# A change to a kernel

A Trainium2 kernel in raw Bass. Each change is traced through the code before it is run; then its result is given, and at the end why.

## The inputs

From the reference program:

~~~python
kernel_name = 'mk_flamingo_gated_d4_seqx_r8_309f21'
~~~

The reference program's inputs, by name, type and shape:

~~~text
x: float32 [2, 512, 128]
ctx_1024: float32 [2, 77, 128]
mask_Bx1xSxS2_if1: int32 [2, 1, 512, 77]
g_xattn: float32 [4]
g_ffn: float32 [4]
L0_xattn_w_sim: float32 [384]
L0_xattn_b_sim: float32 [1]
L0_xattn_W_qv: float32 [512, 128]
L0_xattn_b_qv: float32 [128]
L0_ffn_w1_shared: float32 [128, 512]
L0_ffn_w2_shared: float32 [512, 128]
L0_ffn_w1_routed: float32 [8, 128, 512]
L0_ffn_w2_routed: float32 [8, 512, 128]
L0_ffn_w_router: float32 [128, 8]
L1_xattn_Wq: float32 [128, 1024]
L1_xattn_Wk: float32 [128, 1024]
L1_xattn_Wv: float32 [128, 1024]
L1_xattn_Wo: float32 [1024, 128]
L1_ffn_w1: float32 [512, 128]
L1_ffn_b1: float32 [512]
L1_ffn_w2: float32 [128, 512]
L1_ffn_b2: float32 [128]
L2_xattn_Wq: float32 [128, 128]
L2_xattn_Wk: float32 [128, 128]
L2_xattn_Wv: float32 [128, 128]
L2_xattn_Wo: float32 [128, 128]
L2_xattn_bo: float32 [128]
L2_ffn_w_gate: float32 [512, 128]
L2_ffn_w_up: float32 [512, 128]
L2_ffn_w_down: float32 [128, 512]
L3_xattn_Wq: float32 [128, 128]
L3_xattn_bq: float32 [128]
L3_xattn_Wk: float32 [128, 128]
L3_xattn_bk: float32 [128]
L3_xattn_Wv: float32 [128, 128]
L3_xattn_bv: float32 [128]
L3_ffn_Wr: float32 [128, 8]
L3_ffn_br: float32 [8]
L3_ffn_W1: float32 [8, 128, 512]
L3_ffn_b1: float32 [8, 512]
L3_ffn_W2: float32 [8, 512, 128]
L3_ffn_b2: float32 [8, 128]
~~~

## The kernel

This version passes the check below. Parts that the changes do not touch are left out, as marked.

~~~python
from contextlib import ExitStack
import numpy as np
import concourse.bass as bass
from concourse import mybir
ALU = mybir.AluOpType
ACT = mybir.ActivationFunctionType
F32 = mybir.dt.float32
BF16 = mybir.dt.bfloat16
F32R = mybir.dt.float32r
I32 = mybir.dt.int32
U32 = mybir.dt.uint32
AX = mybir.AxisListType.X
RMAX = bass.bass_isa.ReduceOp.max
RADD = bass.bass_isa.ReduceOp.add
P = 128
B, SEQ, D = 2, 512, 128
TB = SEQ // P
T = B * TB
R = 77
E = 8
FF = 512
C = FF // P
H = 16
HR = H * R
CH = -(-HR // P)
HB = 512 // R
HEADS = [(h, min(h + HB, H)) for h in range(0, H, HB)]
DH1, DH2 = 64, D // H
# ... lines 29 to 34 left out
HALVES = [(h, min(h + 3, half + H // 2)) for half in (0, H // 2) for h in range(half, half + H // 2, 3)]
TCH = [(c, min(c + 4, CH)) for c in range(0, CH, 4)]
EPS = 1e-5
# ... lines 38 to 44 stand in the diff
        self.use = {k: (i % len(banks), i // len(banks)) for i, k in enumerate(keys)}
        assert len(self.use) == len(keys)
    def bank(self, key):
        return self.banks[self.use[key][0]]
    def full(self, key):
        return self.full_sems[self.use[key][0]]
    def free(self, key):
        return self.free_sems[self.use[key][0]]
# ... lines 53 to 56 left out
    def filled(self, key):
        return self.full(key), self.use[key][1] + 1
    def freed(self, key):
        return self.free(key), self.use[key][1] + 1
def bank_keys():
# ... lines 62 to 91 left out
    for layer in ("L1x", "L2x"):
        t += [("lnT", layer, b) for b in range(B)]
        for n in range(T):
            if layer == "L2x" and n < B:
# ... lines 96 to 122 stand in the diff
    with ctx:
        def sb(name, shape, dt=F32):
# ... lines 125 to 141 left out
        wo1 = sb("wo1", [P, H * DH1 // P, D])
# ... lines 143 to 146 left out
        w2x = sb("w2x", [P, 4, D])
# ... lines 148 to 151 left out
        wr3 = sb("wr3", [P, E])
        br3 = sb("br3", [1, E])
        b1_3 = sb("b1_3", [P, E, C])
        ident = sb("ident", [P, P])
        identb = sb("identb", [P, P], BF16)
        ones = sb("ones", [P, P])
        iota8 = sb("iota8", [P, E])
        iotaj = sb("iotaj", [P, NB])
        before = sb("before", [P, P], BF16)
        onesb = sb("onesb", [P, P], BF16)
        headmask = sb("headmask", [P, H])
        magic = sb("magic", [P, 1])
        G = sb("G", [P, 8])
# ... lines 165 to 167 left out
        m1 = sb("m1", [P, B, HR])
        n1 = sb("n1", [P, B, CH, D])
# ... lines 170 to 173 left out
        m3 = sb("m3", [P, B * R])
        cb3 = sb("cb3_row", [1, B * R])
        v3 = sb("v3", [R, B, D])
# ... lines 177 to 179 left out
        guq = sb("guq", [P, 2, FF], BF16)
        dq = sb("dq", [P, C, D], BF16)
        wstat = sb("wstat", [P, 8])
        wall = sb("wall", [P, 8])
        wsc = sb("wsc", [P, 20])
# ... lines 185 to 189 left out
        lnT = sb("lnT", [P, T, P])
        lnTf = lnT[:, :, :].rearrange("p t n -> p (t n)")
        att_all = sb("att_all", [P, B * TB * (R + P)])
        att = att_all[:, 0:B * TB * R].rearrange("p (b t r) -> p b t r", b=B, t=TB)
        attT = att_all[0:R, B * TB * R:].rearrange("r (b n) -> r b n", b=B)
# ... lines 195 to 215 left out
        hT = sb("hT", [P, 2, C, TB * P])
        acc = sb("acc", [P, B, TB, D])
        pmax = sb("pmax", [P, 4, H])
        psums = sb("psums", [P, 4, 2, H])
        xqb = sb("xqb", [P, T, D], BF16)
        xqT = sb("xqT", [P, T * P], BF16)
        hmax = sb("hmax", [P, B * C + 2])
        hall = sb("hall", [P, 2])
        tsc = sb("tsc", [P, 8, T])
        gub = sb("gub", [P, 2, FF], BF16)
        sum3 = sb("sum3", [P, B])
# ... lines 227 to 229 left out
        b1s = sb("b1s", [P, B, C])
        pr = sb("pr", [P, 3, HR])
# ... lines 232 to 239 stand in the diff
        b2s = wb0[0:1, :, :]
        mask = att_all[:, 0:B * TB * R].rearrange("p (n r) -> p n r", r=R).bitcast(I32)
        cw1 = hqT[0:R, 0, 0:B * D].rearrange("r (b d) -> r b d", b=B)
        q2T = hqT
        o2T = hqT
        w1s = prodT
        w2s = acc[:, :, :, :].rearrange("p b t d -> p b (t d)")
# ... lines 247 to 260 left out
        pr4 = [pr[:, 0, :], pr[:, 1, :], pr[:, 2, :], att_all[:, 0:HR]]
# ... lines 262 to 266 left out
        banks = [ctx.enter_context(nc.psum_tensor(f"bank{i}", [P, 512], F32)) for i in range(8)]
# ... lines 268 to 271 left out
        S = ring("S", banks[0:4], s_keys)
        TR = ring("T", banks[4:6], t_keys)
        O = ring("O", banks[6:8], o_keys)
# ... lines 275 to 279 left out
        def loaded(name):
            return ld_sem[name], 16 * DMAS[name]
# ... lines 282 to 302 left out
        ln_ready = sem("ln_ready")
        var_ready = sem("var_ready")
        rstd_ready = sem("rstd_ready")
        xq_ready = sem("xq_ready")
        att_exp = sem("att_exp")
        att_ready = sem("att_ready")
# ... lines 309 to 315 left out
        p_exp = sem("p_exp")
        p_recip = sem("p_recip")
# ... lines 318 to 323 left out
        tscale_ready = sem("tscale_ready")
        gscale_ready = sem("gscale_ready")
        gq_ready = sem("gq_ready")
        gub_ready = sem("gub_ready")
        pick_ready = sem("pick_ready")
        biased = sem("biased")
# ... lines 330 to 338 stand in the diff
            if n % TB == TB - 1:
                return O.filled((layer, n // TB))
            g = T * (layer == "L2x") + n
            return pT_used, g + 1 - g // TB
# ... lines 343 to 412 left out
        def _(pool):
# ... lines 414 to 426 left out
            pool.affine_select(out=ident[:, :], in_=ident[:, :], compare_op=ALU.not_equal, fill=1.0,
                               base=0, pattern=[[-1, P]], channel_multiplier=1).then_inc(const_ready, 1)
            pool.affine_select(out=headmask[:, :], in_=headmask[:, :], compare_op=ALU.is_ge, fill=0.0,
                               base=0, pattern=[[-DH2, H]], channel_multiplier=1).then_inc(pool_step, 1)
            pool.wait_ge(pool_step, 4)
            pool.affine_select(out=headmask[:, :], in_=headmask[:, :], compare_op=ALU.is_ge, fill=0.0,
                               base=DH2 - 1, pattern=[[DH2, H]], channel_multiplier=-1).then_inc(const_ready, 1)
            pool.wait_ge(const_ready, 2)
            pool.tensor_copy(identb[:, :], ident[:, :]).then_inc(const_ready, 1)
            pool.iota(iotaj[:, :], pattern=[[1, NB]], base=0, channel_multiplier=0,
                      allow_small_or_imprecise_dtypes=True).then_inc(const_ready, 1)
            pool.memset(onesb[:, :], 1.0).then_inc(pool_step, 1)
# ... lines 439 to 446 stand in the diff
            inverse_root("L0x")
            pool.memset(xs[:, :, :], 0.0).then_inc(pool_step, 1)
            pool.wait_ge(pool_step, 6)
            pool.iota(xs[:, :, D:W].bitcast(I32), pattern=[[P, NB], [0, W - D]], base=K2 * T * P,
# ... lines 451 to 454 left out
            def add_bias(layer, bias, gate):
# ... lines 456 to 460 left out
                for b in range(B):
                    rows = x[:, b * TB:b * TB + TB, :]
                    pool.wait_ge(*ln_done(layer, b))
                    pool.tensor_tensor(rows, rows, bias[:, :].unsqueeze(1).to_broadcast([P, TB, D]),
                                       ALU.add).then_inc(biased, 1)
            def weight_totals():
                pool.wait_ge(wstat_ready, 1)
                pool.partition_all_reduce(wall[:, 0:2], wstat[:, 0:2], P, RMAX)
# ... lines 469 to 474 stand in the diff
                                       ALU.mult).then_inc(p_ready, 1)
            pool.wait_ge(*loaded("l0x"))
            add_bias("L0x", bqv0, 0)
# ... lines 478 to 500 left out
            pool.wait_ge(*loaded("l2x"))
# ... lines 502 to 509 stand in the diff
                act.wait_ge(*ring_.filled(key))
                act.activation(dst, src, ACT.Copy).then_inc(ring_.free(key), 1)
            def copy_chunks(key, dst, c0, c1):
                bank = TR.bank(key)
                act.wait_ge(*TR.filled(key))
                full = min(c1, HR // P)
                ins = act.activation(dst[:, c0:full, :],
                                     bank[:, 0:(full - c0) * P].rearrange("p (c k) -> p c k", k=P), ACT.Copy)
                if full < c1:
                    ins = act.activation(dst[0:HR - full * P, full, :],
                                         bank[0:HR - full * P, (full - c0) * P:(full - c0 + 1) * P], ACT.Copy)
                ins.then_inc(TR.free(key), 1)
            def transposed(layer, b):
                copy_out(TR, ("lnT", layer, b), lnTf[:, b * SEQ:b * SEQ + SEQ], TR.bank(("lnT", layer, b))[:, :])
            def quantised(layer, b):
                copy_out(TR, ("xqT", layer, b), xqT[:, b * SEQ:b * SEQ + SEQ],
                         TR.bank(("xqT", layer, b))[:, :].bitcast(BF16)[:, 0:SEQ])
# ... lines 527 to 594 left out
            for j in range(NB):
# ... lines 596 to 598 left out
                act.wait_ge(*S.filled(key))
                if j >= 3:
                    act.wait_ge(*O.filled(("dn", j - 3)))
                act.activation(hb[:, j % 3, :, :], S.bank(key)[:, :].rearrange("p (c k) -> p c k", c=C),
# ... lines 603 to 633 stand in the diff
            for b in range(B):
                for c in range(C):
                    key = ("h1", b, c)
# ... lines 637 to 682 stand in the diff
                if ring_.reused(key):
                    pe.wait_ge(*ring_.freed_before(key))
                return ring_.bank(key)
            def transpose_rows(layer, b, rows=ln):
                key = ("lnT", layer, b)
                bank = acquire(TR, key)
                pe.wait_ge(*ln_done(layer, b))
                for t in range(TB):
                    ins = pe.transpose(bank[:, t * P:t * P + P], rows[:, b * TB + t, 0:D], ident[:, :])
                ins.then_inc(TR.full(key), 1)
            def transpose_quantised(layer, b):
                key = ("xqT", layer, b)
                bank = acquire(TR, key)[:, :].bitcast(BF16)
                pe.wait_ge(xq_ready, B * (layer == "L2f") + b + 1)
                for t in range(TB):
                    ins = pe.transpose(bank[:, t * P:t * P + P], xqb[:, b * TB + t, :], identb[:, :])
                ins.then_inc(TR.full(key), 1)
# ... lines 700 to 879 left out
            def attention(layer):
# ... lines 881 to 894 left out
                def weighted(n):
# ... lines 896 to 898 left out
                    pe.wait_ge(*TR.freed(("pT", layer, n, len(TCH) - 1)))
                    for c in range(CH):
                        k = min(P, HR - c * P)
                        w, v = prT[0:k, n % 2, c, :], (n1 if layer == "L1x" else v2)[0:k, n // TB, c, :]
# ... lines 903 to 915 stand in the diff
                    pe.matmul(bank[:, :], w2x[:, 0, :], lnTf[:, b * SEQ:b * SEQ + SEQ],
                              start=True, stop=True).then_inc(S.full(("q2", b)), 1)
                if layer == "L2x":
# ... lines 919 to 921 left out
                    pe.wait_ge(*S.freed(("q2", 0)))
# ... lines 923 to 929 left out
                else:
                    pe.wait_ge(*lnT_done("L1x", 1))
                scores(1)
                scores(2)
                for n in range(T):
                    pe.wait_ge(p_ready, T * (layer == "L2x") + n + 1)
                    for i, (c0, c1) in enumerate(TCH):
                        if i == len(TCH) - 1:
# ... lines 938 to 952 stand in the diff
            pe.wait_ge(wq_ready, 1)
            for b in range(B):
                pe.wait_ge(*TR.freed(("xqT", "L1f", b)))
                for c in range(C):
                    bank = acquire(S, ("h1", b, c))
                    pe.matmul(bank[:, :], fw1q[:, c * P:c * P + P], xqT[:, b * SEQ:b * SEQ + SEQ],
                              start=True, stop=True).then_inc(S.full(("h1", b, c)), 1)
            for b in range(B):
                bank = acquire(O, ("L1f", b))
                pe.wait_ge(hq_ready, b + 1)
                for t in range(TB):
                    n = b * TB + t
                    for c in range(C):
                        ins = pe.matmul(bank[:, t * D:t * D + D], hqb[:, c, n * P:n * P + P], fw2q[:, c, :],
# ... lines 967 to 1048 stand in the diff
            def step(ins):
                steps[0] += 1
                ins.then_inc(dve_step, 1)
                dve.wait_ge(dve_step, steps[0])
# ... lines 1053 to 1071 left out
            def bc(v, n):
                return v.unsqueeze(2).to_broadcast([P, v.shape[1], n])
# ... lines 1074 to 1084 left out
            def head_blocks():
                dve.wait_ge(*S.freed("kv2"))
                dve.wait_ge(const_ready, 6)
                for b in range(B):
                    m = headmask[:, :].unsqueeze(2).to_broadcast([P, H, R])
                    def blocks(w):
                        return kv2T[:, w, b * R:b * R + R].unsqueeze(1).to_broadcast([P, H, R])
# ... lines 1092 to 1103 stand in the diff
                dve.tensor_tensor(att[:, b, :, :], att[:, b, :, :], bc(asum[:, b, :], R), ALU.mult).then_inc(att_ready, 1)
            for b in range(B):
                softmax_in(("sim", b), b)
                dve.tensor_reduce(bat[:, b, 0:1], amax[:, b, :], AX, ALU.max).then_inc(bmax_ready, 1)
# ... lines 1108 to 1217 left out
            for j in range(NB):
# ... lines 1219 to 1221 left out
                dve.wait_ge(*O.filled(key))
                dve.tensor_copy(ysb[:, j % 4, :], O.bank(key)[:, 0:D]).then_inc(O.free(key), 1)
                if j == 2:
                    weight_stats()
                if j == 8:
                    weight_quantise()
# ... lines 1228 to 1264 stand in the diff
            step(dve.reciprocal(wsc[:, 8:9], wsc[:, 3:4]))
            for b in range(B):
# ... lines 1267 to 1269 left out
                dve.tensor_scalar(xqb[:, b * TB:b * TB + TB, :], q, MAGIC, None, ALU.subtract).then_inc(xq_ready, 1)
# ... lines 1271 to 1296 left out
            def finish_l2x(b):
                ts = slice(b * TB, b * TB + TB)
                dve.wait_ge(biased, B + 1 + b + 2)
                update(("o2", b), b, 2)
                normalise("L2f", b)
                dve.wait_ge(*ln_done("L2f", b))
                step(dve.tensor_reduce(tsc[:, 0, ts], ln[:, ts, :], AX, ALU.max, apply_absolute_value=True))
                step(dve.tensor_scalar(tsc[:, 0, ts], tsc[:, 0, ts], 1e-5, 1.0 / QP, ALU.max, ALU.mult))
                step(dve.reciprocal(tsc[:, 1, ts], tsc[:, 0, ts]))
                for t in range(TB):
                    n = b * TB + t
                    ins = dve.tensor_scalar(qtmp[:, b, t, :], ln[:, n, :], tsc[:, 1, n:n + 1], MAGIC, ALU.mult, ALU.add)
                step(ins)
# ... lines 1310 to 1359 stand in the diff
                                         ALU.add).then_inc(S.free(key), 1)
                dve.wait_ge(*S.freed(key))
                step(dve.max(top3[:, b, :], sc3[:, b, :]))
                step(dve.max_index(top3i[:, b, :], top3[:, b, :], sc3[:, b, :]))
                e = dve.value_load(top3i[0:1, b, 0:1], min_val=0, max_val=E - 1)
                dve.tensor_copy(w1s[:, b, :], ex_flat[:, bass.ds(e * (2 * FF), FF)])
# ... lines 1366 to 1376 stand in the diff
    f = {k: np.asarray(v) for k, v in i.items()}
# ... lines 1378 to 1414 left out
~~~

## The check

Each version is built for the chip and then run in the instruction-level simulator with its race detector on. The run must end, and the outputs must be finite and agree with the reference within bounds. A version can fail by a data race, a semaphore race, a deadlock, NaN or inf, wrong values, a read of memory that it has not written, or a refusal by the build. The simulator fills memory that was never written with NaN and refuses most reads of bytes that still belong to an earlier tile.

## Change 1, to the kernel above

~~~diff
--- before.py
+++ after.py
@@ -38,7 +38,8 @@
 MAGIC = 1.5 * 2.0 ** 23
 MASKED = -(2.0 ** 100)
 QP = 127.0
-LAYERS = ["L0x", "L0f", "L1x", "L1f", "L2x", "L2f", "L3x", "L3f"]
+LAYERS = ["L0x", "L0f", "L1x", "L1f", "L2x", "L2f"]
+LN = [(layer, b) for layer in LAYERS for b in range(B)] + [("L3x", 0), ("L3f", 0), ("L3x", 1), ("L3f", 1)]
 class Ring:
     def __init__(self, banks, full, free, keys):
         self.banks, self.full_sems, self.free_sems = banks, full, free
@@ -96,27 +97,27 @@
                 s.append(("q2", n))
             s += [(layer, n, i) for i in range(len(HEADS))]
         for n in range(T):
+            if layer == "L2x" and n == T - 1:
+                t.append(("xqT", "L2f", 0))
             t += [("pT", layer, n, i) for i in range(len(TCH))]
             if n % TB == 0:
                 o.append((layer, n // TB))
-            if n % TB == TB - 1 and layer == "L2x":
-                o.append(("o2", n // TB))
+            if n == TB - 1 and layer == "L2x":
+                o.append(("o2", 0))
         if layer == "L1x":
             t += [("xqT", "L1f", b) for b in range(B)]
             s += [("h1", b, c) for b in range(B) for c in range(C)]
             o += [("L1f", b) for b in range(B)]
-    t += [("xqT", "L2f", b) for b in range(B)]
-    s += [(w, n) for n in range(T) for w in ("gate", "up")]
-    t += [("guT", n) for n in range(T)]
-    o += [("L2f", b) for b in range(B)]
-    t += [("lnT", "L3x", b) for b in range(B)]
-    s += [("s3", b) for b in range(B)]
-    t += [("aT3", b) for b in range(B)]
-    o += [("L3x", b) for b in range(B)]
-    t += [("lnT", "L3f", b) for b in range(B)]
-    s += [("pick", b) for b in range(B)]
-    s += [("h3", b, c) for b in range(B) for c in range(C)]
-    o += [("L3f", b) for b in range(B)]
+    o += [("L2f", 0), ("o2", 1), ("L3x", 0), ("L2f", 1), ("L3f", 0), ("L3x", 1), ("L3f", 1)]
+    s += [(w, n) for n in range(TB + 2) for w in ("gate", "up")]
+    s += [("s3", 0)]
+    s += [(w, n) for n in range(TB + 2, T) for w in ("gate", "up")]
+    s += [("pick", 0), ("s3", 1)] + [("h3", 0, c) for c in range(C)]
+    s += [("pick", 1)] + [("h3", 1, c) for c in range(C)]
+    t += [("guT", n) for n in range(TB)]
+    t += [("xqT", "L2f", 1), ("lnT", "L3x", 0), ("guT", TB), ("guT", TB + 1), ("aT3", 0)]
+    t += [("guT", n) for n in range(TB + 2, T)]
+    t += [("lnT", "L3f", 0), ("lnT", "L3x", 1), ("aT3", 1), ("lnT", "L3f", 1)]
     return s, t, o
 def program(nc, a, out):
     ctx = ExitStack()
@@ -232,8 +233,12 @@
         prT = sb("prT", [P, 2, CH, P])
         kv1T = hT[:, :, :, :].rearrange("p n c k -> p (n c k)")[:, 0:2 * NK1 * B * R].rearrange(
             "p (w c r) -> p w c r", w=2, c=NK1)
-        silu = pr[:, :, 0:FF]
-        guf = prT[:, :, 0:C, :].rearrange("p n c k -> p n (c k)")
+        n1f = n1[:, :, :, :].rearrange("p b c d -> p (b c d)")
+        silu = n1f[:, 0:2 * FF].rearrange("p (n k) -> p n k", n=2)
+        guf = n1f[:, 2 * FF:4 * FF].rearrange("p (n k) -> p n k", n=2)
+        att3 = m1[:, :, :].rearrange("p b n -> p (b n)")[:, E * D:E * D + B * TB * R].rearrange(
+            "p (b t r) -> p b t r", b=B, t=TB)
+        attT3 = wo1[0:R, :, :].rearrange("r c d -> r (c d)").rearrange("r (b n) -> r b n", b=B)
         hqb = wkv1[:, :, :].rearrange("p w n -> p (w n)").bitcast(BF16).rearrange("p (c n) -> p c n", c=C)
         guT = hqb[:, :, :].rearrange("p c n -> p (c n)").rearrange("p (t c k) -> p t c k", t=T, c=C)
         qtmp = wqT1[:, :, :].rearrange("p (b t) d -> p b t d", b=B)
@@ -330,9 +335,9 @@
         x_final = sem("x_final")
         stored = sem("stored")
         def ln_done(layer, b):
-            return ln_ready, 2 * LAYERS.index(layer) + b + 1
+            return ln_ready, LN.index((layer, b)) + 1
         def var_done(layer, b):
-            return var_ready, 2 * LAYERS.index(layer) + b + 1
+            return var_ready, LN.index((layer, b)) + 1
         def lnT_done(layer, b):
             return TR.freed(("lnT", layer, b))
         def pT_read(layer, n):
@@ -439,8 +444,8 @@
             pool.wait_ge(pool_step, 5)
             pool.affine_select(out=before[:, :], in_=onesb[:, :], compare_op=ALU.is_ge, fill=0.0,
                                base=-1, pattern=[[1, P]], channel_multiplier=-1).then_inc(const_ready, 1)
-            def inverse_root(layer):
-                for b in range(B):
+            def inverse_root(layer, bs=range(B)):
+                for b in bs:
                     pool.wait_ge(*var_done(layer, b))
                     pool.tensor_tensor(rstd[:, b * TB:b * TB + TB], var[:, b, :], minus_half[:, :],
                                        ALU.pow).then_inc(rstd_ready, 1)
@@ -469,6 +474,8 @@
                 pool.partition_all_reduce(wall[:, 2:5], wstat[:, 2:5], P, RADD).then_inc(wall_ready, 1)
             def normalise(layer):
                 for n in range(T):
+                    if layer == "L2x" and n == T - 1:
+                        inverse_root("L2f", [0])
                     pool.wait_ge(p_recip, T * (layer == "L2x") + n + 1)
                     v = pr4[n % 4].rearrange("p (h r) -> p h r", h=H)
                     pool.tensor_tensor(v, v, psums[:, n % 4, 1, :].unsqueeze(2).to_broadcast([P, H, R]),
@@ -502,8 +509,10 @@
             inverse_root("L2x")
             add_bias("L2x", bo2, 2)
             normalise("L2x")
-            for layer in ("L2f", "L3x", "L3f"):
-                inverse_root(layer)
+            inverse_root("L2f", [1])
+            for b in range(B):
+                inverse_root("L3x", [b])
+                inverse_root("L3f", [b])
         @block.scalar
         def _(act):
             def copy_out(ring_, key, dst, src):
@@ -603,31 +612,26 @@
                                ACT.Silu).then_inc(S.free(key), 1)
             shared(1)
             transposed("L1x", 0)
-            def attention(layer, scale):
-                base = T * (layer == "L2x")
-                def exps(n):
-                    act.wait_ge(*S.freed((layer, n, len(HEADS) - 1)))
-                    act.activation(pr4[n % 4], pr4[n % 4], ACT.Exp, scale=scale).then_inc(p_exp, 1)
-                if layer == "L2x":
-                    for b in range(B):
-                        transposed("L2x", b)
-                        copy_out(S, ("q2", b), q2T[:, b, :], S.bank(("q2", b))[:, :])
-                exps(0)
-                for n in range(T):
-                    if n >= 2:
-                        act.wait_ge(*pT_read(layer, n - 2))
-                    for i, (c0, c1) in enumerate(TCH):
-                        if i == len(TCH) - 1 and n == 0:
-                            exps(1)
-                        if i == len(TCH) - 1 and n + 2 < T:
-                            exps(n + 2)
-                        copy_chunks(("pT", layer, n, i), prT[:, n % 2, :, :], c0, c1)
-                    if layer == "L2x" and n == TB:
-                        copy_out(O, ("L2x", 0), o2T[:, 0, :], O.bank(("L2x", 0))[:, :])
-                if layer == "L2x":
-                    copy_out(O, ("L2x", 1), o2T[:, 1, :], O.bank(("L2x", 1))[:, :])
+            def exps(layer, n):
+                act.wait_ge(*S.freed((layer, n, len(HEADS) - 1)))
+                act.activation(pr4[n % 4], pr4[n % 4], ACT.Exp,
+                               scale=(DH1 if layer == "L1x" else DH2) ** -0.5).then_inc(p_exp, 1)
+            def p_copy(layer, n, i):
+                if i == 0 and n >= 2:
+                    act.wait_ge(*pT_read(layer, n - 2))
+                copy_chunks(("pT", layer, n, i), prT[:, n % 2, :, :], *TCH[i])
+            def attention_tile(layer, n):
+                p_copy(layer, n, 0)
+                p_copy(layer, n, 1)
+                if n == 0:
+                    exps(layer, 1)
+                if n + 2 < T:
+                    exps(layer, n + 2)
+                p_copy(layer, n, 2)
             transposed("L1x", 1)
-            attention("L1x", DH1 ** -0.5)
+            exps("L1x", 0)
+            for n in range(T):
+                attention_tile("L1x", n)
             for b in range(B):
                 quantised("L1f", b)
             act.wait_ge(s1_ready, 1)
@@ -637,46 +641,89 @@
                     act.wait_ge(*S.filled(key))
                     act.activation(hT[:, b, c, :], S.bank(key)[:, :], ACT.Gelu, bias=wsc[:, 4 + c:5 + c],
                                    scale=wsc[:, 2:3]).then_inc(S.free(key), 1)
-            attention("L2x", DH2 ** -0.5)
-            quantised("L2f", 0)
-            for n in range(T + 2):
-                if n < T:
-                    act.wait_ge(tscale_ready, n // TB + 1)
-                    if n >= 2:
-                        act.wait_ge(*S.freed(("up", n - 2)))
-                    act.wait_ge(*S.filled(("gate", n)))
-                    act.activation(silu[:, n % 2, :], S.bank(("gate", n))[:, :], ACT.Silu,
-                                   scale=tsc[:, 2, n:n + 1]).then_inc(S.free(("gate", n)), 1)
-                if n == 1:
-                    quantised("L2f", 1)
-                if 1 <= n <= T:
-                    m = n - 1
-                    act.wait_ge(gscale_ready, m + 1)
-                    act.activation(guf[:, m % 2, :], guf[:, m % 2, :], ACT.Identity, bias=magic[:, :],
-                                   scale=tsc[:, 5, m:m + 1]).then_inc(gq_ready, 1)
+            def weighted_copy(b):
+                copy_out(O, ("L2x", b), o2T[:, b, :], O.bank(("L2x", b))[:, :])
+            def gate_silu(n):
+                act.wait_ge(tscale_ready, n // TB + 1)
                 if n >= 2:
-                    m = n - 2
-                    copy_out(TR, ("guT", m), guT[:, m, :, :],
-                             TR.bank(("guT", m))[:, :].bitcast(BF16)[:, 0:FF].rearrange("p (c k) -> p c k", c=C))
-            for b in range(B):
-                transposed("L3x", b)
-            for b in range(B):
+                    act.wait_ge(*S.freed(("up", n - 2)))
+                act.wait_ge(*S.filled(("gate", n)))
+                act.activation(silu[:, n % 2, :], S.bank(("gate", n))[:, :], ACT.Silu,
+                               scale=tsc[:, 2, n:n + 1]).then_inc(S.free(("gate", n)), 1)
+            def gu_scale(m):
+                act.wait_ge(gscale_ready, m + 1)
+                act.activation(guf[:, m % 2, :], guf[:, m % 2, :], ACT.Identity, bias=magic[:, :],
+                               scale=tsc[:, 5, m:m + 1]).then_inc(gq_ready, 1)
+            def gu_copy(m):
+                copy_out(TR, ("guT", m), guT[:, m, :, :],
+                         TR.bank(("guT", m))[:, :].bitcast(BF16)[:, 0:FF].rearrange("p (c k) -> p c k", c=C))
+            def exp3(b):
                 act.wait_ge(*S.freed(("s3", b)))
-                act.activation(att[:, b, :, :], att[:, b, :, :], ACT.Exp, scale=D ** -0.5).then_inc(att_exp, 1)
-            for b in range(B):
-                copy_out(TR, ("aT3", b), attT[:, b, :], TR.bank(("aT3", b))[0:R, :])
-            for b in range(B):
+                act.activation(att3[:, b, :, :], att3[:, b, :, :], ACT.Exp, scale=D ** -0.5).then_inc(att_exp, 1)
+            def att3_copy(b):
+                copy_out(TR, ("aT3", b), attT3[:, b, :], TR.bank(("aT3", b))[0:R, :])
+            def transposed_sum(b):
                 key = ("lnT", "L3f", b)
                 act.wait_ge(*TR.filled(key))
                 act.activation(lnTf[:, b * SEQ:b * SEQ + SEQ], TR.bank(key)[:, :], ACT.Copy,
                                accum_out=sum3[:, b:b + 1]).then_inc(TR.free(key), 1)
-            for b in range(B):
+            def relu(b, c0, c1):
                 act.wait_ge(pick_ready, b + 1)
-                for c in range(C):
+                for c in range(c0, c1):
                     key = ("h3", b, c)
                     act.wait_ge(*S.filled(key))
                     act.activation(hT[:, b, c, :], S.bank(key)[:, :], ACT.Relu,
                                    bias=b1s[:, b, c:c + 1]).then_inc(S.free(key), 1)
+            for b in range(B):
+                transposed("L2x", b)
+                copy_out(S, ("q2", b), q2T[:, b, :], S.bank(("q2", b))[:, :])
+            exps("L2x", 0)
+            for n in range(T - 1):
+                attention_tile("L2x", n)
+                if n == TB:
+                    weighted_copy(0)
+            n = T - 1
+            quantised("L2f", 0)
+            gate_silu(0)
+            gate_silu(1)
+            p_copy("L2x", n, 0)
+            p_copy("L2x", n, 1)
+            gu_scale(0)
+            p_copy("L2x", n, 2)
+            gate_silu(2)
+            gu_scale(1)
+            gu_copy(0)
+            weighted_copy(1)
+            gate_silu(3)
+            gu_scale(2)
+            gu_copy(1)
+            gu_scale(3)
+            gu_copy(2)
+            gu_copy(3)
+            quantised("L2f", 1)
+            gate_silu(4)
+            gate_silu(5)
+            transposed("L3x", 0)
+            gu_scale(4)
+            gate_silu(6)
+            gu_scale(5)
+            gu_copy(4)
+            exp3(0)
+            gate_silu(7)
+            gu_scale(6)
+            gu_copy(5)
+            att3_copy(0)
+            gu_scale(7)
+            gu_copy(6)
+            gu_copy(7)
+            transposed_sum(0)
+            transposed("L3x", 1)
+            exp3(1)
+            relu(0, 0, 2)
+            att3_copy(1)
+            relu(0, 2, C)
+            transposed_sum(1)
+            relu(1, 0, C)
         @block.tensor
         def _(pe):
             def acquire(ring_, key):
@@ -903,13 +950,6 @@
                         l, r = (w, v) if layer == "L1x" else (v, w)
                         ins = pe.matmul(o, l, r, start=(c == 0), stop=(c == CH - 1))
                     ins.then_inc(O.full(key) if n % TB == TB - 1 else pT_used, 1)
-                def project(b):
-                    bank = acquire(O, ("o2", b))
-                    pe.wait_ge(*O.freed(("L2x", b)))
-                    for t in range(TB):
-                        o = bank[:, t * D:t * D + D]
-                        ins = pe.matmul(o, o2T[:, b, t * P:t * P + P], w2x[:, 3, :], start=True, stop=True)
-                    ins.then_inc(O.full(("o2", b)), 1)
                 def queries(b):
                     bank = acquire(S, ("q2", b))
                     pe.wait_ge(*lnT_done("L2x", b))
@@ -938,15 +978,91 @@
                             if n + 3 < T:
                                 scores(n + 3)
                             else:
+                                if layer == "L2x" and n == TB + 1:
+                                    project(0)
                                 weighted(n - 1)
                         transpose_chunks(("pT", layer, n, i), pr4[n % 4], c0, c1, ident)
-                    if layer == "L2x" and n == TB + 1:
-                        project(0)
                     if 1 <= n and n + 3 < T:
                         weighted(n - 1)
+                    if layer == "L2x" and n == T - 2:
+                        transpose_quantised("L2f", 0)
+                        gate_up(0)
+                        gate_up(1)
+                if layer == "L2x":
+                    gate_up(2)
                 weighted(T - 1)
-                if layer == "L2x":
-                    project(1)
+            def project(b):
+                bank = acquire(O, ("o2", b))
+                pe.wait_ge(*O.freed(("L2x", b)))
+                for t in range(TB):
+                    o = bank[:, t * D:t * D + D]
+                    ins = pe.matmul(o, o2T[:, b, t * P:t * P + P], w2x[:, 3, :], start=True, stop=True)
+                ins.then_inc(O.full(("o2", b)), 1)
+            def gate_up(n):
+                if n % TB == 0:
+                    pe.wait_ge(*TR.freed(("xqT", "L2f", n // TB)))
+                for w, name in enumerate(("gate", "up")):
+                    bank = acquire(S, (name, n))
+                    pe.matmul(bank[:, :], xqT[:, n * P:n * P + P], guq[:, w, :],
+                              start=True, stop=True).then_inc(S.full((name, n)), 1)
+            def transpose_gu(m):
+                bank = acquire(TR, ("guT", m))[:, :].bitcast(BF16)
+                pe.wait_ge(gub_ready, m + 1)
+                for c in range(C):
+                    ins = pe.transpose(bank[:, c * P:c * P + P], gub[:, m % 2, c * P:c * P + P], identb[:, :])
+                ins.then_inc(TR.full(("guT", m)), 1)
+            def down(m):
+                key = ("L2f", m // TB)
+                bank = acquire(O, key) if m % TB == 0 else O.bank(key)
+                pe.wait_ge(*TR.freed(("guT", m)))
+                for c in range(C):
+                    ins = pe.matmul(bank[:, m % TB * D:(m % TB + 1) * D], guT[:, m, c, :], dq[:, c, :],
+                                    start=(c == 0), stop=(c == C - 1))
+                if m % TB == TB - 1:
+                    ins.then_inc(O.full(key), 1)
+            def scores3(b):
+                bank = acquire(S, ("s3", b))
+                pe.wait_ge(*lnT_done("L3x", b))
+                pe.matmul(bank[:, 0:TB * R].rearrange("p (t r) -> p t r", t=TB), ones[0:1, :],
+                          cb3[:, b * R:b * R + R].unsqueeze(1).to_broadcast([1, TB, R]), start=True, stop=False)
+                for t in range(TB):
+                    ins = pe.matmul(bank[:, t * R:t * R + R], lnT[:, b * TB + t, :], m3[:, b * R:b * R + R],
+                                    start=False, stop=t == TB - 1)
+                ins.then_inc(S.full(("s3", b)), 1)
+            def transpose_att3(b):
+                bank = acquire(TR, ("aT3", b))
+                pe.wait_ge(att_ready, B + b + 1)
+                for t in range(TB):
+                    ins = pe.transpose(bank[0:R, t * P:t * P + P], att3[:, b, t, :], ident[:, :])
+                ins.then_inc(TR.full(("aT3", b)), 1)
+            def values3(b):
+                bank = acquire(O, ("L3x", b))
+                pe.wait_ge(*TR.freed(("aT3", b)))
+                for t in range(TB):
+                    ins = pe.matmul(bank[:, t * D:t * D + D], attT3[:, b, t * P:t * P + P], v3[:, b, :],
+                                    start=True, stop=True)
+                ins.then_inc(O.full(("L3x", b)), 1)
+            def pick(b):
+                bank = acquire(S, ("pick", b))
+                pe.wait_ge(*lnT_done("L3f", b))
+                pe.wait_ge(*loaded("l3f"))
+                pe.matmul(bank[0:1, 0:E], sum3[:, b:b + 1], wr3[:, :], start=True, stop=True).then_inc(S.full(("pick", b)), 1)
+            def last_up(b, c0, c1):
+                pe.wait_ge(pick_ready, b + 1)
+                for c in range(c0, c1):
+                    bank = acquire(S, ("h3", b, c))
+                    pe.matmul(bank[:, :], w1s[:, b, c * P:c * P + P], lnTf[:, b * SEQ:b * SEQ + SEQ],
+                              start=True, stop=True).then_inc(S.full(("h3", b, c)), 1)
+            def last_down(b):
+                bank = acquire(O, ("L3f", b))
+                pe.wait_ge(*S.freed(("h3", b, C - 1)))
+                pe.matmul(bank[:, :].rearrange("p (t d) -> p t d", t=TB), ones[0:1, :],
+                          b2s[:, b, :].unsqueeze(1).to_broadcast([1, TB, D]), start=True, stop=False)
+                for t in range(TB):
+                    for c in range(C):
+                        ins = pe.matmul(bank[:, t * D:t * D + D], hT[:, b, c, t * P:t * P + P], w2s[:, b, c * P:c * P + P],
+                                        start=False, stop=t == TB - 1 and c == C - 1)
+                ins.then_inc(O.full(("L3f", b)), 1)
             attention("L1x")
             for b in range(B):
                 transpose_quantised("L1f", b)
@@ -967,82 +1083,42 @@
                                         start=(c == 0), stop=(c == C - 1))
                 ins.then_inc(O.full(("L1f", b)), 1)
             attention("L2x")
-            transpose_quantised("L2f", 0)
-            for n in range(T + 3):
-                if n == 2:
-                    transpose_quantised("L2f", 1)
-                if n < T:
-                    if n % TB == 0:
-                        pe.wait_ge(*TR.freed(("xqT", "L2f", n // TB)))
-                    for w, name in enumerate(("gate", "up")):
-                        bank = acquire(S, (name, n))
-                        pe.matmul(bank[:, :], xqT[:, n * P:n * P + P], guq[:, w, :],
-                                  start=True, stop=True).then_inc(S.full((name, n)), 1)
-                if 2 <= n <= T + 1:
-                    m = n - 2
-                    bank = acquire(TR, ("guT", m))[:, :].bitcast(BF16)
-                    pe.wait_ge(gub_ready, m + 1)
-                    for c in range(C):
-                        ins = pe.transpose(bank[:, c * P:c * P + P], gub[:, m % 2, c * P:c * P + P], identb[:, :])
-                    ins.then_inc(TR.full(("guT", m)), 1)
-                if n >= 3:
-                    m = n - 3
-                    key = ("L2f", m // TB)
-                    bank = acquire(O, key) if m % TB == 0 else O.bank(key)
-                    pe.wait_ge(*TR.freed(("guT", m)))
-                    for c in range(C):
-                        ins = pe.matmul(bank[:, m % TB * D:(m % TB + 1) * D], guT[:, m, c, :], dq[:, c, :],
-                                        start=(c == 0), stop=(c == C - 1))
-                    if m % TB == TB - 1:
-                        ins.then_inc(O.full(key), 1)
-            for b in range(B):
-                transpose_rows("L3x", b)
-            for b in range(B):
-                bank = acquire(S, ("s3", b))
-                pe.wait_ge(*lnT_done("L3x", b))
-                pe.matmul(bank[:, 0:TB * R].rearrange("p (t r) -> p t r", t=TB), ones[0:1, :],
-                          cb3[:, b * R:b * R + R].unsqueeze(1).to_broadcast([1, TB, R]), start=True, stop=False)
-                for t in range(TB):
-                    ins = pe.matmul(bank[:, t * R:t * R + R], lnT[:, b * TB + t, :], m3[:, b * R:b * R + R],
-                                    start=False, stop=t == TB - 1)
-                ins.then_inc(S.full(("s3", b)), 1)
-            for b in range(B):
-                bank = acquire(TR, ("aT3", b))
-                pe.wait_ge(att_ready, B + b + 1)
-                for t in range(TB):
-                    ins = pe.transpose(bank[0:R, t * P:t * P + P], att[:, b, t, :], ident[:, :])
-                ins.then_inc(TR.full(("aT3", b)), 1)
-            for b in range(B):
-                bank = acquire(O, ("L3x", b))
-                pe.wait_ge(*TR.freed(("aT3", b)))
-                for t in range(TB):
-                    ins = pe.matmul(bank[:, t * D:t * D + D], attT[:, b, t * P:t * P + P], v3[:, b, :],
-                                    start=True, stop=True)
-                ins.then_inc(O.full(("L3x", b)), 1)
-            for b in range(B):
-                transpose_rows("L3f", b)
-            pe.wait_ge(*loaded("l3f"))
-            for b in range(B):
-                bank = acquire(S, ("pick", b))
-                pe.wait_ge(*lnT_done("L3f", b))
-                pe.matmul(bank[0:1, 0:E], sum3[:, b:b + 1], wr3[:, :], start=True, stop=True).then_inc(S.full(("pick", b)), 1)
-            for b in range(B):
-                pe.wait_ge(pick_ready, b + 1)
-                for c in range(C):
-                    bank = acquire(S, ("h3", b, c))
-                    pe.wait_ge(*lnT_done("L3f", b))
-                    pe.matmul(bank[:, :], w1s[:, b, c * P:c * P + P], lnTf[:, b * SEQ:b * SEQ + SEQ],
-                              start=True, stop=True).then_inc(S.full(("h3", b, c)), 1)
-            for b in range(B):
-                bank = acquire(O, ("L3f", b))
-                pe.wait_ge(*S.freed(("h3", b, C - 1)))
-                pe.matmul(bank[:, :].rearrange("p (t d) -> p t d", t=TB), ones[0:1, :],
-                          b2s[:, b, :].unsqueeze(1).to_broadcast([1, TB, D]), start=True, stop=False)
-                for t in range(TB):
-                    for c in range(C):
-                        ins = pe.matmul(bank[:, t * D:t * D + D], hT[:, b, c, t * P:t * P + P], w2s[:, b, c * P:c * P + P],
-                                        start=False, stop=t == TB - 1 and c == C - 1)
-                ins.then_inc(O.full(("L3f", b)), 1)
+            transpose_gu(0)
+            gate_up(3)
+            project(1)
+            down(0)
+            for m in range(1, TB):
+                transpose_gu(m)
+                down(m)
+            transpose_quantised("L2f", 1)
+            gate_up(4)
+            gate_up(5)
+            transpose_rows("L3x", 0)
+            scores3(0)
+            transpose_gu(4)
+            gate_up(6)
+            down(4)
+            transpose_gu(5)
+            gate_up(7)
+            transpose_att3(0)
+            down(5)
+            values3(0)
+            for m in range(6, T):
+                transpose_gu(m)
+                down(m)
+            transpose_rows("L3f", 0)
+            pick(0)
+            transpose_rows("L3x", 1)
+            scores3(1)
+            last_up(0, 0, 2)
+            transpose_att3(1)
+            last_up(0, 2, C)
+            values3(1)
+            last_down(0)
+            transpose_rows("L3f", 1)
+            pick(1)
+            last_up(1, 0, C)
+            last_down(1)
         @block.vector
         def _(dve):
             steps = [0]
@@ -1092,12 +1168,12 @@
                     dve.tensor_tensor(k2blk[:, b, :, :], blocks(0), m, ALU.mult)
                     dve.tensor_tensor(v2T[b].rearrange("p (h r) -> p h r", h=H), blocks(1), m,
                                       ALU.mult).then_inc(v2T_ready, 1)
-            def softmax_in(bank_key, b):
+            def softmax_in(bank_key, b, att=att):
                 v = S.bank(bank_key)[:, 0:TB * R].rearrange("p (t r) -> p t r", t=TB)
                 dve.wait_ge(*S.filled(bank_key))
                 step(dve.tensor_reduce(amax[:, b, :], v, AX, ALU.max))
                 dve.tensor_tensor(att[:, b, :, :], v, bc(amax[:, b, :], R), ALU.subtract).then_inc(S.free(bank_key), 1)
-            def softmax_out(b, count):
+            def softmax_out(b, count, att=att):
                 dve.wait_ge(att_exp, count)
                 step(dve.tensor_reduce(asum[:, b, :], att[:, b, :, :], AX, ALU.add))
                 step(dve.reciprocal(asum[:, b, :], asum[:, b, :]))
@@ -1228,37 +1304,38 @@
             add_shared(1)
             combine(0)
             combine(1)
-            def attention(layer, finish):
-                base = T * (layer == "L2x")
-                def less_max(n):
-                    if n >= 4:
-                        dve.wait_ge(*TR.filled(("pT", layer, n - 4, len(TCH) - 1)))
-                    for i, (h0, h1) in enumerate(HEADS):
-                        key = (layer, n, i)
-                        v = S.bank(key)[:, 0:(h1 - h0) * R].rearrange("p (h r) -> p h r", h=h1 - h0)
-                        dve.wait_ge(*S.filled(key))
-                        step(dve.tensor_reduce(pmax[:, n % 4, h0:h1], v, AX, ALU.max))
-                        dve.tensor_tensor(pr4[n % 4][:, h0 * R:h1 * R].rearrange("p (h r) -> p h r", h=h1 - h0), v,
-                                          bc(pmax[:, n % 4, h0:h1], R), ALU.subtract).then_inc(S.free(key), 1)
-                less_max(0)
-                for n in range(T):
+            def less_max(layer, n):
+                if n >= 4:
+                    dve.wait_ge(*TR.filled(("pT", layer, n - 4, len(TCH) - 1)))
+                for i, (h0, h1) in enumerate(HEADS):
+                    key = (layer, n, i)
+                    v = S.bank(key)[:, 0:(h1 - h0) * R].rearrange("p (h r) -> p h r", h=h1 - h0)
+                    dve.wait_ge(*S.filled(key))
+                    step(dve.tensor_reduce(pmax[:, n % 4, h0:h1], v, AX, ALU.max))
+                    dve.tensor_tensor(pr4[n % 4][:, h0 * R:h1 * R].rearrange("p (h r) -> p h r", h=h1 - h0), v,
+                                      bc(pmax[:, n % 4, h0:h1], R), ALU.subtract).then_inc(S.free(key), 1)
+            def sums(layer, n):
+                dve.wait_ge(p_exp, T * (layer == "L2x") + n + 1)
+                step(dve.tensor_reduce(psums[:, n % 4, 0, :], pr4[n % 4].rearrange("p (h r) -> p h r", h=H),
+                                       AX, ALU.add))
+                dve.reciprocal(psums[:, n % 4, 1, :], psums[:, n % 4, 0, :]).then_inc(p_recip, 1)
+            def attention(layer, tiles):
+                less_max(layer, 0)
+                for n in range(tiles):
                     if 1 <= n < T - 1:
-                        less_max(n + 1)
-                    dve.wait_ge(p_exp, base + n + 1)
-                    step(dve.tensor_reduce(psums[:, n % 4, 0, :], pr4[n % 4].rearrange("p (h r) -> p h r", h=H),
-                                           AX, ALU.add))
-                    dve.reciprocal(psums[:, n % 4, 1, :], psums[:, n % 4, 0, :]).then_inc(p_recip, 1)
+                        less_max(layer, n + 1)
+                    sums(layer, n)
                     if n == 0:
-                        less_max(1)
-                finish(0)
-                finish(1)
+                        less_max(layer, 1)
             def finish_l1x(b):
                 update(("L1x", b), b, 1)
                 normalise("L1f", b)
                 dve.wait_ge(*ln_done("L1f", b))
                 step(dve.tensor_reduce(hmax[:, 2 * b:2 * b + 1], ln[:, b * TB:b * TB + TB, :].rearrange("p t d -> p (t d)"),
                                        AX, ALU.max, apply_absolute_value=True))
-            attention("L1x", finish_l1x)
+            attention("L1x", T)
+            finish_l1x(0)
+            finish_l1x(1)
             dve.tensor_tensor(hmax[:, B * C:B * C + 1], hmax[:, 0:1], hmax[:, 2:3], ALU.max).then_inc(amax_ready, 1)
             dve.wait_ge(amax_all, 1)
             step(dve.tensor_scalar(wsc[:, 3:4], hall[:, 0:1], 1e-6, 1.0 / QP, ALU.max, ALU.mult))
@@ -1310,50 +1387,39 @@
                 dve.tensor_scalar(xqb[:, ts, :], qtmp[:, b, :, :], MAGIC, QP, ALU.subtract, ALU.min).then_inc(xq_ready, 1)
                 dve.tensor_scalar(tsc[:, 3, ts], tsc[:, 0, ts], wsc[:, 15:16], None, ALU.mult)
                 dve.tensor_scalar(tsc[:, 2, ts], tsc[:, 0, ts], wsc[:, 14:15], None, ALU.mult).then_inc(tscale_ready, 1)
-            attention("L2x", finish_l2x)
-            def down_update(m):
-                key = ("L2f", m // TB)
-                ins = dve.scalar_tensor_tensor(x[:, m, :], O.bank(key)[:, m % TB * D:(m % TB + 1) * D], tsc[:, 6, m:m + 1],
-                                               x[:, m, :], ALU.mult, ALU.add)
-                return ins
-            for n in range(T + 1):
-                if n < T:
-                    dve.wait_ge(*S.filled(("up", n)))
-                    dve.wait_ge(*S.freed(("gate", n)))
-                    g = guf[:, n % 2, :]
-                    if n >= 2:
-                        dve.wait_ge(gub_ready, n - 1)
-                    dve.scalar_tensor_tensor(g, S.bank(("up", n))[:, :], tsc[:, 3, n:n + 1], silu[:, n % 2, :],
-                                             ALU.mult, ALU.mult).then_inc(S.free(("up", n)), 1)
-                    dve.wait_ge(*S.freed(("up", n)))
-                    step(dve.tensor_reduce(tsc[:, 4, n:n + 1], g, AX, ALU.max, apply_absolute_value=True))
-                    step(dve.tensor_scalar(tsc[:, 4, n:n + 1], tsc[:, 4, n:n + 1], 1e-5, 1.0 / QP, ALU.max, ALU.mult))
-                    dve.reciprocal(tsc[:, 5, n:n + 1], tsc[:, 4, n:n + 1]).then_inc(gscale_ready, 1)
-                if n >= 1:
-                    m = n - 1
-                    if m >= 2:
-                        dve.wait_ge(*TR.filled(("guT", m - 2)))
-                    dve.wait_ge(gq_ready, m + 1)
-                    dve.tensor_scalar(gub[:, m % 2, :], guf[:, m % 2, :], MAGIC, QP, ALU.subtract,
-                                      ALU.min).then_inc(gub_ready, 1)
-            step(dve.tensor_scalar(tsc[:, 6, :], tsc[:, 4, :], wsc[:, 16:17], G[:, 6:7], ALU.mult, ALU.mult))
-            for b in range(B):
-                key = ("L2f", b)
+            def gate_up(n):
+                dve.wait_ge(*S.filled(("up", n)))
+                dve.wait_ge(*S.freed(("gate", n)))
+                g = guf[:, n % 2, :]
+                if n >= 2:
+                    dve.wait_ge(gub_ready, n - 1)
+                dve.scalar_tensor_tensor(g, S.bank(("up", n))[:, :], tsc[:, 3, n:n + 1], silu[:, n % 2, :],
+                                         ALU.mult, ALU.mult).then_inc(S.free(("up", n)), 1)
+                dve.wait_ge(*S.freed(("up", n)))
+                step(dve.tensor_reduce(tsc[:, 4, n:n + 1], g, AX, ALU.max, apply_absolute_value=True))
+                step(dve.tensor_scalar(tsc[:, 4, n:n + 1], tsc[:, 4, n:n + 1], 1e-5, 1.0 / QP, ALU.max, ALU.mult))
+                dve.reciprocal(tsc[:, 5, n:n + 1], tsc[:, 4, n:n + 1]).then_inc(gscale_ready, 1)
+            def gu_round(m):
+                if m >= 2:
+                    dve.wait_ge(*TR.filled(("guT", m - 2)))
+                dve.wait_ge(gq_ready, m + 1)
+                dve.tensor_scalar(gub[:, m % 2, :], guf[:, m % 2, :], MAGIC, QP, ALU.subtract,
+                                  ALU.min).then_inc(gub_ready, 1)
+            def finish_l2f(b):
+                key, ts = ("L2f", b), slice(b * TB, b * TB + TB)
+                step(dve.tensor_scalar(tsc[:, 6, ts], tsc[:, 4, ts], wsc[:, 16:17], G[:, 6:7], ALU.mult, ALU.mult))
                 dve.wait_ge(*O.filled(key))
                 for m in range(b * TB, b * TB + TB):
-                    ins = down_update(m)
+                    ins = dve.scalar_tensor_tensor(x[:, m, :], O.bank(key)[:, m % TB * D:(m % TB + 1) * D],
+                                                   tsc[:, 6, m:m + 1], x[:, m, :], ALU.mult, ALU.add)
                 ins.then_inc(O.free(key), 1)
                 dve.wait_ge(*O.freed(key))
                 normalise("L3x", b)
-            for b in range(B):
-                softmax_in(("s3", b), b)
-            for b in range(B):
-                softmax_out(b, B + b + 1)
-            for b in range(B):
+            def finish_l3x(b):
                 update(("L3x", b), b, 3)
                 normalise("L3f", b)
-            dve.wait_ge(*loaded("l3f"))
-            for b in range(B):
+            def pick(b):
+                dve.wait_ge(*loaded("l3f"))
                 key = ("pick", b)
                 dve.wait_ge(*S.filled(key))
                 dve.scalar_tensor_tensor(sc3[:, b, :], S.bank(key)[0:1, 0:E], 1.0 / SEQ, br3[:, :], ALU.mult,
@@ -1366,11 +1432,47 @@
                 dve.tensor_copy(w2s[:, b, :], ex_flat[:, bass.ds(e * (2 * FF) + FF, FF)])
                 dve.tensor_copy(b2s[:, b, :], b2_flat[:, bass.ds(e * D, D)])
                 dve.tensor_copy(b1s[:, b, :], b1_flat[:, bass.ds(e * C, C)]).then_inc(pick_ready, 1)
-            for b in range(B):
+            def finish_l3f(b):
                 rows, key = x[:, b * TB:b * TB + TB, :], ("L3f", b)
                 dve.wait_ge(*O.filled(key))
                 dve.scalar_tensor_tensor(rows, O.bank(key)[:, :].rearrange("p (t d) -> p t d", t=TB), G[:, 7:8],
                                          rows, ALU.mult, ALU.add).then_inc(x_final, 1)
+            attention("L2x", TB + 1)
+            less_max("L2x", TB + 2)
+            sums("L2x", TB + 1)
+            less_max("L2x", TB + 3)
+            sums("L2x", TB + 2)
+            finish_l2x(0)
+            sums("L2x", TB + 3)
+            gate_up(0)
+            gate_up(1)
+            gu_round(0)
+            gate_up(2)
+            gu_round(1)
+            gate_up(3)
+            gu_round(2)
+            gu_round(3)
+            finish_l2x(1)
+            finish_l2f(0)
+            gate_up(4)
+            gate_up(5)
+            gu_round(4)
+            softmax_in(("s3", 0), 0, att3)
+            gate_up(6)
+            gu_round(5)
+            softmax_out(0, B + 1, att3)
+            gate_up(7)
+            gu_round(6)
+            gu_round(7)
+            finish_l3x(0)
+            finish_l2f(1)
+            pick(0)
+            softmax_in(("s3", 1), 1, att3)
+            softmax_out(1, B + 2, att3)
+            finish_l3f(0)
+            finish_l3x(1)
+            pick(1)
+            finish_l3f(1)
 def layout(i):
     def rows(w, n):
         return w.reshape(n, 128, -1).transpose(1, 0, 2)
~~~

### Trace

1. Hunks in order.
 - `LAYERS` loses L3x/L3f, and `LN` lists the (layer, b) order.
 - `bank_keys` reorders the tails of S, T and O.
 - `silu` and `guf` move to `n1f`; `att3` goes in `m1`, `attT3` in `wo1`.
 - `ln_done`/`var_done` use `LN.index`.
 - Pool: `inverse_root` takes `bs`, and L2f/0 runs before tile 7.
 - ACT, PE and DVE: the L2x tail, L2f, L3x and L3f become helpers called in a hand-interleaved order.
 - `softmax_in`/`softmax_out` take `att`; `finish_l2f` computes `tsc[:, 6, ts]` per half.

2. Shapes. HR = 1232, CH = 10, and `n1` holds 2·10·128 = 2560 columns. `silu` is 0:1024 and `guf` 1024:2048, so both fit. `m1` holds 2464; `att3` is 1024:1640. `wo1` flattens to 8·128 = 1024, exactly B·512, on 77 partitions. All are fp32 SBUF operands of ACT, DVE or PE, hence legal.

3. Is the LN order the real one? DVE normalises L2f0 (`finish_l2x(0)`), L2f1, L3x0 (`finish_l2f(0)`), L3f0, L3x1, L3f1. Pool runs L2f[0], L2f[1], then L3x, L3f per b. `LN` gives the same order: indices 10, 11, 12, 13, 14, 15. Layers up to L2f keep their old numbers. The rstd wait inside `normalise` is left out.

4. S ring, four banks; let gate 0 be on bank k. PE issues gate_up 0,1 after tile 6 (scores(7) went out at n = 4), then 2, 3, 4, 5, s3/0, 6, 7, pick0, s3/1, h3/0 (0,1 then 2,3), pick1, h3/1. The key list agrees. After twelve gate/up keys: s3/0 on k (after gate4), gate6 k+1 (up4), up6 k+2 (gate5), gate7 k+3 (up5), up7 k (s3/0), pick0 k+1 (gate6), s3/1 k+2 (up6), h3/0/0 k+3 (gate7). Several predecessors' releases are tested with the engine orders below.

5. T ring. List: pT6, xqT0, pT7×3, guT0..3, xqT1, lnT L3x0, guT4, guT5, aT3/0, guT6, guT7, lnT L3f0, lnT L3x1, aT3/1, lnT L3f1. PE fills in that order, and ACT frees in it: `quantised("L2f", 0)`, three `p_copy`, `gu_copy(0..3)`, `quantised(1)`, `transposed("L3x", 0)`, `gu_copy(4)`, `gu_copy(5)`, `att3_copy(0)`, and so on. Counts agree.

6. O ring, two banks: L2x0 a, o2/0 b, L2x1 a, L2f0 b, o2/1 a, L3x0 b, L2f1 a, L3f0 b, L3x1 a, L3f1 b. PE at n = 5: `project(0)` precedes `weighted(4)`, which acquires L2x1. `project(0)` waits for the ACT `weighted_copy(0)` after tile 4, and that needs `weighted(3)`, issued at the end of n = 4. Later `down(4)` takes L2f1 before `values3(0)` takes L3x0, out of list order, but on different banks: a after o2/1, b after L2f0. Per-bank order holds.

7. Can the L2x tail deadlock? DVE: less_max(6), sums(5), less_max(7), sums(6), `finish_l2x(0)`. ACT `exps(6)` in tile 4 needs less_max(6), which needs pT2 filled and scores(6). `exps(7)` in tile 5 needs less_max(7), after sums(5), after `exps(5)` of tile 3. `finish_l2x(0)` needs o2/0 from PE n = 5 and Pool's L2f[0], which runs after tile 6's normalise, whose p_recip came from sums(6). It raises xq_ready to 3; `transpose_quantised` waits for 2+0+1 = 3. No cycle.

8. First gate trips. PE fills gate/up 0 and 1, then tile 7 chunks. ACT: silu 0, 1, p_copy 7/0 (pT_used ≥ 14-3 = 11, from `weighted(5)`), 7/1, `gu_scale(0)`. DVE gate_up(0) gives gscale 1; gate_up(1); gu_round(0) waits gq 1. PE `gate_up(2)` needs gate0 and up0 freed; both were freed. ACT silu 2 follows p_copy 7/2, filled by PE before `gate_up(2)`. DVE gate_up(2) waits gub ≥ 1, given. PE `project(1)` waits for `weighted_copy(1)`, behind `gu_copy(0)`, which `transpose_gu(0)` already feeds. Closed.

9. Middle trip. `transpose_rows("L3x", 0)` needs `finish_l2f(0)`, needing `down(3)`, issued earlier. ACT `transposed` follows silu 4, 5, whose banks were filled before it. `scores3(0)` needs gate4 freed: done. DVE gu_round(4) waits gq 5, from the scale after `transposed`; softmax_in frees k; PE `gate_up(7)` gets up7. gu_round(5) waits gq 6: `gu_scale(5)` follows silu 6, which PE `gate_up(6)` feeds before `down(4)`. `exp3(0)` makes att_exp 3 and softmax_out waits B+1 = 3; PE waits att_ready 3. gate_up(7) on DVE needs silu 7, after exp3: fine.

10. Last trips. `pick(0)` on DVE follows `finish_l2f(1)`, fed by `down(7)`. PE pick0 needs gate6 freed and `transposed_sum(0)`. h3/0/2 follows pick0, freed on DVE; h3/0/3 follows s3/1, freed by softmax_in. ACT does `exp3(1)`, relu 0–1, `att3_copy(1)`, relu 2–3; PE does `last_up(0,0,2)`, `transpose_att3(1)`, `last_up(0,2,C)`. DVE `finish_l3f(0)` needs `last_down(0)`, queued after `values3(1)`, which needs only aT3/1 and bank a freed by `finish_l2f(1)`. pick1 follows h3/0/0, freed by relu. It ends.

11. Reuse of bytes.
 - `silu`/`guf` overwrite `n1`, read last by L1x `weighted`; ordered through L1x finishes and the later L2x chain.
 - `pr4[3]` lies in `att_all`, and `att3` avoids it. `guf` leaving `prT` protects p_copy 7.
 - `o2T[:, 1]` overwrites `q2T[:, 1]` after scores(7), earlier in PE order than `weighted(7)`; the Trainium skill states matmuls complete in program order.
 - `transposed_sum(0)` overwrites lnT half 0 after `scores3(0)`: its filled wait comes from a later PE transpose.
 - `w1s`, `w2s`, `b2s` half 0 are now written before `finish_l3x(1)`, but `finish_l3f(0)` stands before it, so their readers are done.

 DMA targets of the "l3f" load are in lines left out.

12. Removed waits. `last_up` drops `lnT_done("L3f", b)`, but `pick(b)` on the same queue already waits for it. DVE reads `tsc[:, 3]` after S.freed(gate n), which ACT raises only after tscale_ready, incremented by the write following it. The Trainium skill says same-engine waits are often required; this chain supplies one. `tsc[:, 4]` and `tsc[:, 6]` go through `step`.

13. Weighing: rings, counts and aliases close on every traced schedule. The riskiest new access is `att3`/`guf` over `m1` and `n1`, closed for the printed users by the S.filled waits in `softmax_in` and `gate_up`. What stays open is only unseen loads and the rstd wait. The forecast is a pass.

Verdict before the run: it passes the check (chance of passing: 84 in 100).

### Result

The version deadlocked.

~~~text
DeadlockException: Deadlock detected!
simulate(): machine quiescent with 6 timeline(s) still parked — deadlock:
  Core 0: PE is stuck at I-2822 (EventSemaphore, just before kernel.py:1059): O0_free (Sem114) is 19 and must be >= 20. Everything found on this core that adds to it has run; DVE I-3796 (TensorScalarPtr, kernel.py:1145) is the last in program order.
  Core 0: ACT is stuck at I-3967 (EventSemaphore, just after kernel.py:675): barrier_Pool_Activation_PE_DVE_SP_release (Sem97) is 0 and must be >= 1. PL I-3976 (EventSemaphore) would add 4, but comes 1 instruction after I-3975, where PL is stuck.
  Core 0: SP is stuck at I-494 (DMACopy, kernel.py:415): x_final (Sem194) is 1 and must be >= 2. DVE I-3960 (TensorScalarPtr, kernel.py:1438) would add 1, but DVE is stuck at it.
  Core 0: DVE is stuck at I-3960 (TensorScalarPtr, kernel.py:1438): O0_full (Sem112) is 20 and must be >= 21. PE I-2839 (Matmult, kernel.py:1063) would add 1, but comes 17 instructions after I-2822, where PE is stuck.
  Core 0: PL is stuck at I-3975 (EventSemaphore, just after kernel.py:450): barrier_Pool_Activation_PE_DVE_SP_gather (Sem96) is 1 and must be >= 4. SP I-3972 (Drain, just after kernel.py:415) would add 1, but comes 2 instructions after I-494, where SP is stuck; 2 more instructions would add to it.
~~~

## Trying a fix

PE is stuck with O0_free at 19 of 20. DVE is stuck at `finish_l3f(1)` with O0_full at 20 of 21, which PE would raise in `last_down(1)`. So the wait is `acquire(O, ("L3f", 1))`. The new O list alternates banks and puts L3x/0, L3f/0 and L3f/1 on the same one. `finish_l3f(0)` raises only `x_final` (SP's line shows 1) and never `O.free`. Before the change the two L3f keys ended the list, so each was the last user of its bank and owed no release. A repair must supply a released predecessor. Swapping L3f/0 and L3x/1 does so: L3f/1 then follows L3x/1, and L3f/0 follows L2f/1 on the other bank. It also matches PE's order, `values3(1)` before `last_down(0)`, and leaves the store's `x_final` signal alone.

~~~diff
--- before.py
+++ after.py
@@ -109,5 +109,5 @@
             s += [("h1", b, c) for b in range(B) for c in range(C)]
             o += [("L1f", b) for b in range(B)]
-    o += [("L2f", 0), ("o2", 1), ("L3x", 0), ("L2f", 1), ("L3f", 0), ("L3x", 1), ("L3f", 1)]
+    o += [("L2f", 0), ("o2", 1), ("L3x", 0), ("L2f", 1), ("L3x", 1), ("L3f", 0), ("L3f", 1)]
     s += [(w, n) for n in range(TB + 2) for w in ("gate", "up")]
     s += [("s3", 0)]
~~~

L3x/1 waits for the release of L3x/0 in `finish_l3x(0)`, L3f/0 for that of L2f/1 in `finish_l2f(1)`, and L3f/1 for that of L3x/1 in `finish_l3x(1)`. DVE reaches each without needing the fill that waits on it. The bank totals do not change, and the two unreleased keys are again last. What remains is a race or a wrong value that the deadlock hid, in half 1 of the last layer or in a left-out load. Chance of passing: 86 in 100.

The patched version passed the check.

The run confirms that the swap ends the deadlock and that no race or wrong value showed behind it; the patched version was not run on a chip. It cures the fault and reorders no instruction: PE already issued `values3(1)` before `last_down(0)`. The forecast's releases of the L3x banks in `finish_l3x` rest on `update`, whose body is left out, so that was a guess, which the pass supports.

## Why change 1 failed

`Ring` assigns banks by `i % len(banks)` and gives each one a full and a free semaphore. The rule comes from this code: a reused bank needs an increment from its previous reader, because `acquire` waits for that release before PE may fill the bank again.

What protected these lines before was the tail of the list, where both L3x keys stood before both L3f keys and nothing reused an L3f bank.

A chip would likely hang too, since the Trainium skill's page "Debugging Trainium Hangs" lists unsatisfiable semaphore waits as a cause (not run).

The trace in hindsight. Step 6 went wrong. It closed with "Per-bank order holds", which tested the order of acquisition and not whether each use is released. It assumed that each reader of an O bank increments `O.free`.

The deciding comparison was printed: `finish_l2f` has `ins.then_inc(O.free(key), 1)`, and `finish_l3f` has no such increment. Set beside step 6's own "L3f0 b, L3x1 a, L3f1 b", it shows that the wait in `last_down(1)` can never be met.

Step 10 went from `finish_l3f(0)` to pick1 and said "It ends" without walking `last_down(1)`. Step 13 repeated that the rings close.

Step 11's reason for `w1s`, `w2s` and `b2s`, that `finish_l3f(0)` precedes `finish_l3x(1)`, holds for the readers of the new values. It leaves open whether earlier users of those bytes are finished before `pick(0)` writes them. The patched version showed no failure there. The S banks in step 4 and the T order in step 5 recount correctly.

To carry over. When a change reorders the keys of a bank ring, pair each key with the previous key on its bank and find the printed increment of the free semaphore by that previous key's reader. In such a ring, a key for which nothing increments the free semaphore is safe only as the last use of its bank.
